# Graph attention, then three edge-conditioned message-passing layers with batch norm

A Trainium2 kernel in raw Bass, and a series of changes to it. Each change is traced through the code, then its result is given.

The 200000 edges are cut into 53 groups of 3840; the Vector engine ranks each edge inside its block of 128 nodes and writes a table row into `ridx`, and Pool scatters the edge attributes to `attr_table` by indirect DMA. Edges that find no slot go to rows from `TRASH` on and are handled later by runtime loops over left-over groups. The attention phase walks 49 blocks in 9 chunks each: PE gathers rows by one-hot matmuls, Vector and Scalar weigh them, PE sums them in PSUM bank 6, and `keep_block` copies each block into `sums`. After normalisation three layers add messages through PSUM bank 7 into `agg` and pass them through two products with batch norm. Hand-written semaphores order everything; on the Vector engine `link` increments `s_step` at an instruction's completion and waits for that count.

## The inputs

The reference program's inputs, by name, type and shape:

~~~text
x: float32 [6250, 128]
src: int32 [200000]
dst: int32 [200000]
edge_attr_128: float32 [200000, 128]
edge_weight: float32 [200000]
L0_gnn_W: float32 [128, 128]
L0_gnn_a: float32 [1, 256]
L1_gnn_W1: float32 [3, 128, 128]
L1_gnn_b1: float32 [3, 128]
L1_gnn_g_mlp: float32 [3, 128]
L1_gnn_be_mlp: float32 [3, 128]
L1_gnn_W2: float32 [3, 128, 128]
L1_gnn_b2: float32 [3, 128]
L1_gnn_g_out: float32 [3, 128]
L1_gnn_be_out: float32 [3, 128]
~~~

## The kernel

This version passes the check below. Parts that the changes do not touch are left out, as marked.

~~~python
from contextlib import ExitStack
import concourse.bass as bass
from concourse import mybir
ALU = mybir.AluOpType
ACT = mybir.ActivationFunctionType
AX = mybir.AxisListType
F32 = mybir.dt.float32
I32 = mybir.dt.int32
BF16 = mybir.dt.bfloat16
RED = bass.bass_isa.ReduceOp
P = 128
D = 128
NODES = 6250
EDGES = 200000
LAYERS = 3
BLOCKS = -(-NODES // P)
LAST = NODES - (BLOCKS - 1) * P
COLS = BLOCKS * P
CHUNK = 512
CHUNKS = -(-COLS // CHUNK)
BY_CHUNK = CHUNK // P
SPLIT_AT = CHUNKS // 2 * BY_CHUNK
HALVES = ((0, SPLIT_AT), (SPLIT_AT, BLOCKS))
WINDOW = 128
PARTS = 3
ROW = D + 2
SUM = D + 1
S1, S2 = D, D + 1
BY_BANK = CHUNK // ROW
FILLS = -(-BLOCKS // BY_BANK)
ATT_ROWS = 50 * P
AGG_COLS = 50 * P
LN_EPS = 1e-05
BN_EPS = 1e-05
ALPHA = 0.2
T = 30
GE = P * T
FULL = EDGES // GE
GROUPS = FULL + 1
TAIL = EDGES - FULL * GE
TAIL_AT = EDGES - GE
TAIL_T = (GE - TAIL) // P
TAIL_P = (GE - TAIL) % P
COLUMNS = GROUPS * T
SLOTS = P * BLOCKS
TRASH = GROUPS * SLOTS
FIELDS = 5
SORTED = 3 * BLOCKS
OH_T = T + 2
HALF_T = T // 2
A_TILES = 6
A_CHUNKS = -(-GROUPS // A_TILES)
A_SLOTS = 3
A_COL = ROW + 3
LEAD = 2
G_TILES = 7
G_CHUNKS = BLOCKS // G_TILES
G_HALVES = 2 * G_CHUNKS
BANKS = 7
G_LEAD = 3
FIRST = 4
STEP = 3
STEPS = T // STEP
NONE = GROUPS
FILL_SEMS = 6
FILL = 9
LOADS_FIRST = 32
LOADS_THEN = 80
assert 0 < TAIL < GE and TAIL_P == 64 and G_TILES * G_CHUNKS == BLOCKS and G_HALVES == 2 * BANKS and A_CHUNKS % A_SLOTS == 0
def build(nc, x, src, dst, edge_attr, edge_weight, W, a, W1, b1, g_mlp, be_mlp, W2, b2, g_out, be_out, out):
    ctx = ExitStack()
    with ctx:
        def sb(name, shape, dt=F32):
            return ctx.enter_context(nc.sbuf_tensor(name, shape, dt))
        def sem(name):
            return ctx.enter_context(nc.semaphore(name))
        att_rows = nc.dram_tensor("att_rows", (ATT_ROWS, PARTS * ROW), BF16).ap()
        h_rows = nc.dram_tensor("h_rows", (COLS, ROW), F32).ap()
        rows_by_block = nc.dram_tensor("rows_by_block", (BLOCKS, 2, GROUPS, P), BF16).ap()
        rows_by_group = nc.dram_tensor("rows_by_group", (GROUPS, BLOCKS, P), BF16).ap()
        attr_table = nc.dram_tensor("attr_by_slot", (TRASH + GE, D), F32).ap()
        gin_rows = [nc.dram_tensor(f"gin_rows{n}", (NODES, D), F32).ap() for n in range(LAYERS)]
        left_src = nc.dram_tensor("left_src", (P, (GROUPS + 1) * T), I32).ap()
        left_dst = nc.dram_tensor("left_dst", (P, (GROUPS + 1) * T), I32).ap()
        left_eid = nc.dram_tensor("left_eid", (P, (GROUPS + 1) * T), I32).ap()
        left_w = nc.dram_tensor("left_w", (P, (GROUPS + 1) * T), F32).ap()
        left_u = nc.dram_tensor("left_u", (P, (GROUPS + 1) * T), F32).ap()
# ... lines 88 to 95 left out
        ident = sb("ident", [P, P])
        ones = sb("ones", [P, P])
        tri = sb("tri", [P, P], BF16)
        iota_row = sb("iota_row", [P, P])
        iota_one = sb("iota_one", [P, P])
        lane_one = sb("lane_one", [P, 1])
        trash_row = sb("trash_row", [P, T], I32)
        shifts = sb("shifts", [P, BLOCKS])
        group_row = sb("group_row", [P, GROUPS])
        zeros = sb("zeros", [P, 392])
        stat = sb("stat", [P, 7, BLOCKS])
        ln = sb("ln", [P, BLOCKS, 6])
        ln_mv = sb("ln_mv", [P, BLOCKS, 2])
# ... lines 109 to 129 left out
        OVER, TOP = 92416, 229344
        assert nc.sbuf_base <= OVER
        def placed(name, shape, dt, at):
            size = (2 if dt == BF16 else 4)
            for n in shape[1:]:
                size *= n
            end = at + -(-size // 32) * 32
            assert OVER <= at and end <= TOP, (name, at, end)
            return nc.alloc_sbuf_tensor_at(name, shape, dt, offset=at), end
        SORTED_AT = TOP - 42528
# ... lines 140 to 206 left out
        ps = ctx.enter_context(nc.psum_tensor("ps", [P, 8, CHUNK], F32))
# ... lines 208 to 215 left out
        TURNS = {t: k * CHUNKS for k, t in enumerate(["att_in", "gin_in"] + [f"gin_out{n}" for n in range(LAYERS)])}
# ... lines 217 to 223 left out
        s_abuf = [sem(f"attr_loaded{n}") for n in range(2)]
        s_scat = [sem(f"attr_scattered{n}") for n in range(2)]
        s_flag, s_count, s_list, s_left = sem("left_flags"), sem("left_counted"), sem("left_listed"), sem("left_mask_stored")
        s_win = [sem(f"h_windows_loaded{n}") for n in range(A_SLOTS)]
        s_row = [sem(f"rows_loaded{n}") for n in range(A_CHUNKS)]
        s_thot, s_given, s_zl, s_ez, s_e = sem("turned_hot_ready"), sem("rows_given"), sem("leaky_ready"), sem("exp_ready"), sem("e_ready")
        s_shot, s_val, s_added, s_kept = sem("src_hot_ready"), sem("val_ready"), sem("val_summed"), sem("block_kept")
        s_z = sem("z_ready")
        s_own = sem("own_rows_loaded")
        s_elu, s_expm = sem("elu_in_ready"), sem("elu_exp_ready")
        s_la = {t: sem(f"left_{t}") for t in ("loaded", "gathered", "z", "zl", "ez", "e", "val", "hot", "win", "added", "done", "masked")}
        s_gin_row = [sem(f"gin_rows_stored{n}") for n in range(LAYERS)]
        s_lo, s_attr = [sem(f"src_rows_loaded{c}") for c in range(G_CHUNKS)], [sem(f"slot_attr_loaded{c}") for c in range(G_CHUNKS)]
        s_part, s_rest = sem("part_ready"), sem("rest_ready")
        s_sturned, s_gath, s_pre, s_msg, s_dhot = sem("src_turned_ready"), sem("rows_gathered"), sem("message_summed"), sem("message_ready"), sem("dst_hot_ready")
        s_used, s_agg = sem("message_used"), sem("window_added")
        s_lg = [{t: sem(f"gleft_{t}{n}") for t in ("loaded", "gathered", "raw", "msg", "hot", "win", "added", "done")} for n in range(LAYERS)]
        s_summed = sem("all_messages_summed")
        s_mm, s_mmk, s_mmv = sem("product"), sem("product_kept"), sem("product_kept_by_dve")
        s_bnv, s_bns, s_bnp, s_act = sem("bn_var"), sem("bn_std"), sem("bn_scale"), sem("normed_kept")
        s_out = sem("out_stored")
        s_pool = sem("pool_may_go")
        block = ctx.enter_context(nc.Block())
        def edge_columns(t):
            return t[0:FULL * GE].rearrange("(g p t) -> p g t", p=P, t=T)
        def rows_of(t, c):
            if c == CHUNKS - 1:
                return t[0:LAST, c * CHUNK:c * CHUNK + D]
            return t[:, c * CHUNK:(c + 1) * CHUNK].rearrange("p (b d) -> p b d", d=D)
        def width(c):
            return min(CHUNK, NODES - c * CHUNK)
        def blocks_of(c):
            return [(b, LAST if b == BLOCKS - 1 else P) for b in range(4 * c, min(4 * c + 4, BLOCKS))]
        def chunks_before(n, m):
            return (2 * n + m) * CHUNKS
        def kept_by_dve(m, c):
            return m == 1 and c % 3 != 1
        def wait_kept(eng, n, m, c):
            by_dve = kept_by_dve(m, c)
            count = sum(kept_by_dve(k, t) == by_dve for k in range(2) for t in range(CHUNKS)) * n
            count += sum(kept_by_dve(k, t) == by_dve for k in range(m + 1) for t in range(CHUNKS) if k < m or t <= c)
            eng.wait_ge(s_mmv if by_dve else s_mmk, count)
        PIECES = ((0, 25), (25, BLOCKS))
        def sums_of(begin, end):
            return sums[:, begin * SUM:end * SUM].rearrange("p (b c) -> p b c", c=SUM)
        loads = [(g, h * HALF_T, HALF_T) for g in range(FULL) for h in range(2)] + [(FULL, TAIL_T, T - TAIL_T)]
        def scattered(k):
            return 16 * sum(n for _, _, n in loads[k % 2:k + 1:2])
        def a_tiles(c):
            return min(A_TILES, GROUPS - c * A_TILES)
        def a_spans(c):
            n = a_tiles(c)
            return [(0, 2, 3)] if n == A_TILES else [(0, 1, 3), (1, 1, n - 3)]
        def given(slot, k):
            return ps[:, 2 * slot + k // 3, k % 3 * A_COL:(k % 3 + 1) * A_COL]
        def half_of(h):
            c, second = h // 2, h % 2
            first = c * G_TILES + (FIRST if second else 0)
            return first, (G_TILES - FIRST if second else FIRST), h % BANKS
        def window_at(reg):
            return nc.s_assert_within(reg, 0, NODES - 1, skip_runtime_bounds_check_because="a window begins at a destination")
        @block.sync
        def _(sp):
            def store_rows(to, ready, before, done):
                for c in range(CHUNKS):
                    sp.wait_ge(ready, before + c + 1)
                    rows = to[c * CHUNK:min((c + 1) * CHUNK, NODES)]
                    sp.dma_start(rows if c == CHUNKS - 1 else rows.rearrange("(b p) d -> p b d", p=P),
                                 rows_of(flat, c)).then_inc(done, 16)
# ... lines 293 to 359 left out
            def listed(t, g, most):
                return sp.value_load(t[0:1, g], min_val=0, max_val=most)
            def load_left(columns, done, freed):
                most = listed(rounds_i, slice(0, 1), GROUPS + 1)
                with sp.Fori(0, most) as j:
                    g, steps = listed(group_i, bass.ds(j, 1), GROUPS), listed(steps_i, bass.ds(j, 1), STEPS)
                    with sp.Fori(0, steps) as s:
                        sp.wait_ge(freed, STEPS * j + s + 1)
                        for to, of in columns:
                            sp.dma_start(to, of[:, bass.ds(g * T + s * STEP, STEP)]).then_inc(done, 16)
            load_left(((lidx[:, 0, :], left_src), (lidx[:, 1, :], left_dst), (lsm[:, 0, :], left_w), (lsm[:, 1, :], left_u)),
                      s_la["loaded"], s_la["done"])
            for k in range(LOADS_THEN, len(loads)):
                load_half(k)
            sp.wait_ge(s_kept, BLOCKS)
            sp.dma_start(own[:, :, :], h_rows.rearrange("(b p) c -> p b c", p=P)).then_inc(s_own, 16)
            store_rows(gin_rows[0], s_normed[1], 0, s_gin_row[0])
            slots = attr_table[0:TRASH].rearrange("(g p b) d -> g p (b d)", p=P, b=BLOCKS)
            sources = rows_by_group.rearrange("g b s -> g (b s)")
            def load_chunk(n, g, c):
                at = slice(g, g + 1) if isinstance(g, int) else bass.ds(g, 1)
                done = n * GROUPS + g
                sp.wait_ge(s_gath, G_HALVES * done + 2 * c + 2 - G_HALVES + G_HALVES)
                sp.dma_start(src_turned[:, c * G_TILES * P:(c + 1) * G_TILES * P],
                             sources[at, c * G_TILES * P:(c + 1) * G_TILES * P].rearrange("o e -> (o e)").partition_broadcast(P)).then_inc(s_lo[c], 16)
                sp.wait_ge(s_used, G_HALVES * done + 2 * c + 2 - G_HALVES + G_HALVES)
                sp.dma_start(attr[:, c * G_TILES:(c + 1) * G_TILES, :].rearrange("p b d -> p (b d)"),
                             slots[at, :, c * G_TILES * D:(c + 1) * G_TILES * D].rearrange("o p e -> (o p) e")).then_inc(s_attr[c], 16)
# ... lines 388 to 404 left out
        def _(pool):
# ... lines 406 to 409 left out
                               base=0, pattern=[[-1, P]], channel_multiplier=1)
            pool.affine_select(out=tri[:, :], in_=tri[:, :], compare_op=ALU.is_gt, fill=0.0,
                               base=0, pattern=[[1, P]], channel_multiplier=-1).then_inc(s_const, 1)
            pool.iota(iota_row[:, :], [[1, P]], base=0, channel_multiplier=0, allow_small_or_imprecise_dtypes=True)
            pool.iota(iota_one[:, :], [[1, P]], base=1, channel_multiplier=0, allow_small_or_imprecise_dtypes=True)
            pool.iota(lane_one[:, :], [[1, 1]], base=1, channel_multiplier=1, allow_small_or_imprecise_dtypes=True)
            pool.iota(trash_row[:, :], [[P, T]], base=TRASH, channel_multiplier=1)
            pool.iota(shifts[:, :], [[P, BLOCKS]], base=1, channel_multiplier=0, allow_small_or_imprecise_dtypes=True)
            pool.iota(less[:, :], [[1, 1]], base=-NONE, channel_multiplier=1, allow_small_or_imprecise_dtypes=True)
            pool.iota(group_row[:, :], [[SLOTS, GROUPS]], base=-BLOCKS - 1, channel_multiplier=0, allow_small_or_imprecise_dtypes=True)
            pool.iota(iota_b[:, :, :], [[1, BLOCKS], [0, T]], base=1, channel_multiplier=0, allow_small_or_imprecise_dtypes=True)
            pool.iota(iota_q[:, :, :], [[1, P], [0, T]], base=1, channel_multiplier=0,
                      allow_small_or_imprecise_dtypes=True).then_inc(s_const, 1)
            pool.wait_ge(s_extent, 1)
            pool.partition_all_reduce(gneg[:, :], dneg[:, :], P, RED.max).then_inc(s_extents, 1)
            pool.wait_ge(s_raw_used, 1)
            pool.iota(part_i[:, 0:FULL, :], [[GE, FULL], [1, T]], base=0, channel_multiplier=T)
            pool.iota(part_i[:, FULL, :], [[P, T]], base=TAIL_AT, channel_multiplier=1).then_inc(s_listed, 1)
            def scatter_half(k):
                g, t0, n = loads[k]
                pool.wait_ge(s_abuf[k % 2], 16 * (k // 2 + 1))
                pool.wait_ge(s_ridx, g + 1)
                if k % 2 == 0 and g % FILL == 0:
                    pool.wait_ge(s_fill[g // FILL], 16 * min(FILL, GROUPS - g))
                for t in range(n):
                    pool.indirect_dma_start(
                        out=attr_table, out_offset=bass.IndirectOffsetOnAxis(ap=ridx[:, g, t0 + t:t0 + t + 1], axis=0),
                        in_=abuf[:, k % 2, t, :], in_offset=None).then_inc(s_scat[k % 2], 16)
            def listed(t, g, most):
                return pool.value_load(t[0:1, g], min_val=0, max_val=most)
            def gather_left(gathers, ready, each, done):
                most = listed(rounds_i, slice(0, 1), GROUPS + 1)
                with pool.Fori(0, most) as j:
                    steps = listed(steps_i, bass.ds(j, 1), STEPS)
                    with pool.Fori(0, steps) as s:
                        pool.wait_ge(ready, 16 * each * (STEPS * j + s + 1))
                        pool.sem_inc(s_pool, 1)
                        for k in range(STEP):
                            for to, of, idx in gathers:
                                pool.indirect_dma_start(out=to[:, k, :], out_offset=None, in_=of,
                                                        in_offset=bass.IndirectOffsetOnAxis(ap=idx[:, k:k + 1], axis=0)).then_inc(done, 16)
            for k in range(LOADS_THEN):
                scatter_half(k)
# ... lines 453 to 483 left out
            def keep_base(g):
                act.wait_ge(s_base, g + 1)
                act.activation(blk_hot[g % 2][:, :, 1], ps[:, g % 2, 0:BLOCKS], ACT.Copy).then_inc(s_based, 1)
# ... lines 487 to 515 left out
            def load_rows(b, c):
                at = c * A_TILES * P
                n = a_tiles(c) * P
                of = rows_by_block.rearrange("b f g s -> b f (g s)")[slice(b, b + 1) if isinstance(b, int) else bass.ds(b, 1), :, at:at + n]
                act.dma_start(turned_hot[:, :, at:at + n], of.rearrange("o f e -> (o f) e").partition_broadcast(P)).then_inc(s_row[c], 16)
# ... lines 521 to 540 left out
            def listed(t, g, most):
                return act.value_load(t[0:1, g], min_val=0, max_val=most)
# ... lines 543 to 578 left out
                def message(g, h):
                    first, tiles, bank = half_of(h)
                    act.wait_ge(s_pre, G_HALVES * (n * GROUPS + g) + h + 1 + BANKS)
                    act.activation(attr[:, first:first + tiles, :], attr[:, first:first + tiles, :], ACT.Relu).then_inc(s_msg, 1)
# ... lines 583 to 589 left out
                def keep(m, c):
                    to, w = (flat, agg)[m], width(c)
                    act.wait_ge(s_mm, chunks_before(n, m) + c + 1)
                    act.activation(to[:, c * CHUNK:c * CHUNK + w], ps[:, 4 + c % 4, 0:w], ACT.Identity,
                                   bias=par[:, 3 * m, n:n + 1]).then_inc(s_mmk, 1)
                def normalise(m, c):
                    to, w = (flat, agg)[m], width(c)
                    act.activation(to[:, c * CHUNK:c * CHUNK + w], to[:, c * CHUNK:c * CHUNK + w],
                                   ACT.Identity if m == 1 and n == LAYERS - 1 else ACT.Relu,
                                   bias=bn_t[:, 5:6], scale=bn_t[:, 3:4]).then_inc(s_act, 1)
# ... lines 600 to 614 left out
        def _(vec):
            steps = [0]
            def link(ins):
                steps[0] += 1
                ins.then_inc(s_step, 1)
                vec.wait_ge(s_step, steps[0])
            def moments(begin, end):
                for b in range(begin, end):
                    ins = vec.bn_stats(ln[:, b, :], nodes[:, b, :])
                link(ins)
                for b in range(begin, end):
                    ins = vec.bn_aggr(ln_mv[:, b, :], ln[:, b, :])
                link(ins)
                vec.tensor_scalar(stat[:, 3, begin:end], ln_mv[:, begin:end, 1], LN_EPS, None, ALU.add).then_inc(s_var, 1)
# ... lines 629 to 693 left out
            def point_blocks(g):
                vec.tensor_tensor(blk_hot[g % 2][:, :, 2:OH_T], iota_b[:, :, :], hi_bf[:, g, :].unsqueeze(1).to_broadcast([P, BLOCKS, T]),
                                  ALU.is_equal).then_inc(s_blk, 1)
            def spread_fields(g):
                if g >= 2:
                    vec.wait_ge(s_perm, g - 1)
                vec.wait_ge(s_blk, g + 1)
                vec.tensor_tensor(field[g % 2][:, :, :].rearrange("p (f b) t -> p f b t", b=BLOCKS),
                                  blk_hot[g % 2][:, :, 2:OH_T].unsqueeze(1).to_broadcast([P, FIELDS, BLOCKS, T]),
                                  fld[:, :, g, :].unsqueeze(2).to_broadcast([P, FIELDS, BLOCKS, T]), ALU.mult).then_inc(s_fld, 1)
            def flat_of(t):
                return t[:, :, :].rearrange("p b t -> p (b t)")
            point_blocks(0)
            spread_fields(0)
            for g in range(GROUPS):
                vec.wait_ge(s_based, g + 1)
                vec.tensor_tensor_scan(flat_of(scan), flat_of(keep_mask), flat_of(blk_hot[g % 2]), 0.0, ALU.mult, ALU.add).then_inc(s_rank, 1)
                if g + 1 < GROUPS:
                    if g >= 1:
                        vec.wait_ge(s_base, g)
                    point_blocks(g + 1)
                vec.wait_ge(s_rank, 3 * g + 1)
                vec.tensor_tensor(scan[:, :, 2:OH_T], scan[:, :, 2:OH_T], blk_hot[g % 2][:, :, 2:OH_T], ALU.mult).then_inc(s_rank, 1)
                if g + 1 < GROUPS:
                    spread_fields(g + 1)
                vec.wait_ge(s_rank, 3 * g + 2)
                vec.tensor_reduce(rank[:, g, :], scan[:, :, 2:OH_T].rearrange("p b t -> p t b"), AX.X, ALU.add).then_inc(s_rank, 1)
                vec.wait_ge(s_rank, 3 * g + 3)
                if g >= 1:
                    vec.wait_ge(s_perm, g)
                vec.tensor_tensor(pos_hot[:, :, :], iota_q[:, :, :], rank[:, g, :].unsqueeze(1).to_broadcast([P, P, T]),
                                  ALU.is_equal).then_inc(s_pos, 1)
                vec.scalar_tensor_tensor(ridx[:, g, :], rank[:, g, :], float(BLOCKS), row_part[:, g, :], ALU.mult, ALU.add)
                link(vec.tensor_scalar(left_over[:, g, :], rank[:, g, :], P + 0.5, None, ALU.is_gt))
                link(vec.scalar_tensor_tensor(left_over[:, g, :], rank[:, g, :], 0.5, left_over[:, g, :], ALU.is_lt, ALU.max))
                vec.copy_predicated(ridx[:, g, :], left_over[:, g, :].bitcast(I32), trash_row[:, :]).then_inc(s_ridx, 1)
            vec.wait_ge(s_ridx, GROUPS)
            vec.memset(left_over[:, FULL, 0:TAIL_T], 0.0)
            link(vec.memset(left_over[0:TAIL_P, FULL, TAIL_T:TAIL_T + 1], 0.0))
            vec.tensor_reduce(flag[:, :], left_over[:, :, :], AX.X, ALU.max).then_inc(s_flag, 1)
            def turn_hot(b, c):
                at, n = c * A_TILES * P, a_tiles(c) * P
                vec.wait_ge(s_row[c], 16 * (b + 1))
                vec.tensor_scalar(turned_hot[:, :, at:at + n], turned_hot[:, :, at:at + n], lane_one[:, 0:1], None, ALU.is_equal).then_inc(s_thot, 1)
            def of_block(t, b, c):
                n = a_tiles(c)
                at = b * GROUPS + c * A_TILES
                return t[:, at:at + n] if isinstance(b, int) else t[:, bass.ds(at, n)]
            def keep_block(b):
                vec.wait_ge(s_added, A_CHUNKS * (b + 1) + A_SLOTS)
                to = sums[:, b * SUM:(b + 1) * SUM] if isinstance(b, int) else sums[:, bass.ds(b * SUM, SUM)]
                vec.tensor_copy(to, ps[:, 6, 0:SUM]).then_inc(s_kept, 1)
            def attend(b, c):
                k, n, slot = A_CHUNKS * b + c, a_tiles(c), c % A_SLOTS
                vec.wait_ge(s_given, k + 1)
                for bank, banks, tiles in a_spans(c):
                    of = ps[:, 2 * slot + bank:2 * slot + bank + banks, 0:tiles * A_COL].rearrange("p b (k c) -> p b k c", c=A_COL)[:, :, :, S2:A_COL]
                    to = z[:, 0, slot, 3 * bank:3 * bank + banks * tiles].rearrange("p (b k) -> p b k", k=tiles)
                    ins = vec.tensor_reduce(to, of, AX.X, ALU.add)
                ins.then_inc(s_z, 1)
                vec.wait_ge(s_added, k + 1)
                vec.tensor_tensor(src_hot[:, slot, 0:n, :], iota_one[:, :].unsqueeze(1).to_broadcast([P, n, P]),
                                  of_block(low_lo, b, c).unsqueeze(2).to_broadcast([P, n, P]), ALU.is_equal).then_inc(s_shot, 1)
                vec.wait_ge(s_z, k + 1)
                vec.scalar_tensor_tensor(z[:, 1, slot, 0:n], z[:, 0, slot, 0:n], ALPHA, z[:, 0, slot, 0:n], ALU.mult, ALU.max).then_inc(s_zl, 1)
            def weigh(b, c):
                k, n, slot = A_CHUNKS * b + c, a_tiles(c), c % A_SLOTS
                vec.wait_ge(s_ez, k + 1)
                vec.tensor_tensor(val[:, slot, 0:n, D], z[:, 2, slot, 0:n], of_block(low_w, b, c), ALU.mult).then_inc(s_e, 1)
            def block_of(b, more, first=False):
                for c in range(A_CHUNKS):
                    attend(b, c)
                    if c + LEAD < A_CHUNKS:
                        turn_hot(b, c + LEAD)
                    elif more:
                        turn_hot(b + 1, c + LEAD - A_CHUNKS)
                    weigh(b, c)
                    if c == 1 and not first:
                        keep_block(b - 1)
# ... lines 773 to 785 left out
            vec.tensor_scalar(places[0:GROUPS, :], iota_row[0:GROUPS, 0:GROUPS + 1], rank_of[0:GROUPS, 0:1], flag_of[0:GROUPS, 0:1],
                              ALU.is_equal, ALU.mult).then_inc(s_flag, 1)
            vec.wait_ge(s_count, 3)
            link(vec.tensor_scalar(group_i[:, :], ps[0:1, 7, 8:8 + GROUPS + 1], float(NONE), None, ALU.add))
            link(vec.tensor_scalar(list_f[:, 0, :], iota_row[0:1, 0:GROUPS + 1], left_n[:, 0:1], None, ALU.is_lt))
            vec.tensor_scalar(steps_i[:, :], list_f[:, 0, :], float(STEPS - 1), 1.0, ALU.mult, ALU.add)
            vec.tensor_scalar(windows_i[:, :], list_f[:, 0, :], float(BLOCKS - 1), 1.0, ALU.mult, ALU.add)
            vec.tensor_scalar(rounds_i[:, :], left_n[:, :], 1.0, None, ALU.add).then_inc(s_list, 1)
            with vec.Fori(1, BLOCKS - 1) as b:
                block_of(b, True)
            block_of(BLOCKS - 1, False)
            keep_block(BLOCKS - 1)
            def listed(t, g, most):
                return vec.value_load(t[0:1, g], min_val=0, max_val=most)
            vec.sem_inc(s_la["done"], 1)
            vec.wait_ge(s_list, 1)
            with vec.Fori(0, listed(rounds_i, slice(0, 1), GROUPS + 1)) as j:
                windows = listed(windows_i, bass.ds(j, 1), BLOCKS)
                with vec.Fori(0, listed(steps_i, bass.ds(j, 1), STEPS)) as s:
                    q = STEPS * j + s
                    vec.wait_ge(s_la["gathered"], 16 * 2 * STEP * (q + 1))
                    vec.tensor_tensor(lsm[:, 2, :], lx[:, :, S2], ly[:, :, S1], ALU.add).then_inc(s_la["z"], 1)
                    vec.wait_ge(s_la["loaded"], 16 * 4 * (q + 1))
                    vec.scalar_tensor_tensor(ly[:, 0, 0:STEP], lidx[:, 0, :], 1.0, lsm[:, 1, :], ALU.add, ALU.mult).then_inc(s_la["masked"], 1)
                    vec.wait_ge(s_la["z"], q + 1)
                    vec.scalar_tensor_tensor(lsm[:, 3, :], lsm[:, 2, :], ALPHA, lsm[:, 2, :], ALU.mult, ALU.max).then_inc(s_la["zl"], 1)
                    vec.wait_ge(s_la["ez"], q + 1)
                    vec.tensor_tensor(lx[:, :, D], lsm[:, 4, :], lsm[:, 0, :], ALU.mult).then_inc(s_la["e"], 1)
                    vec.wait_ge(s_la["e"], q + 1)
                    vec.tensor_tensor(lx[:, :, 0:D], lx[:, :, 0:D], lx[:, :, D:SUM].to_broadcast([P, STEP, D]), ALU.mult).then_inc(s_la["val"], 1)
                    with vec.Fori(0, windows) as w:
                        vec.wait_ge(s_la["masked"], q + 1)
                        vec.scalar_tensor_tensor(lhot[:, :, :], ly[:, 0, 0:STEP].unsqueeze(2).to_broadcast([P, STEP, P]), shifts[:, bass.ds(w, 1)],
                                                 iota_row[:, :].unsqueeze(1).to_broadcast([P, STEP, P]), ALU.subtract, ALU.is_equal).then_inc(s_la["hot"], 1)
                        vec.wait_ge(s_la["win"], BLOCKS * q + w + 1)
                        part = sums[:, bass.ds(w * SUM, SUM)]
                        vec.tensor_tensor(part, part, ps[:, 7, 0:SUM], ALU.add).then_inc(s_la["added"], 1)
                        vec.wait_ge(s_la["added"], BLOCKS * q + w + 1)
                    vec.sem_inc(s_la["done"], 1)
            def spread(t, begin, end):
                return t[:, begin:end].unsqueeze(2).to_broadcast([P, end - begin, D])
            vec.wait_ge(s_kept, BLOCKS + 1)
            vec.wait_ge(s_own, 16)
            for half, (begin, end) in enumerate(HALVES):
                rows = sums_of(begin, end)
                total = rows[:, :, D]
                link(vec.tensor_scalar(stat[:, 0, begin:end], total, 0.0, None, ALU.is_equal))
                vec.tensor_scalar(stat[:, 2, begin:end], stat[:, 0, begin:end], -1.0, 1.0, ALU.mult, ALU.add)
                link(vec.tensor_tensor(stat[:, 1, begin:end], total, stat[:, 0, begin:end], ALU.add))
                link(vec.reciprocal(stat[:, 3, begin:end], stat[:, 1, begin:end]))
                link(vec.tensor_tensor(stat[:, 2, begin:end], stat[:, 2, begin:end], stat[:, 3, begin:end], ALU.mult))
                link(vec.tensor_tensor(rows[:, :, 0:D], rows[:, :, 0:D], spread(stat[:, 2, :], begin, end), ALU.mult))
                for b in range(begin, end):
                    ins = vec.scalar_tensor_tensor(rows[:, b - begin, 0:D], own[:, b, 0:D], stat[:, 0, b:b + 1], rows[:, b - begin, 0:D],
                                                   ALU.mult, ALU.add)
                ins.then_inc(s_elu, 1)
                vec.wait_ge(s_elu, half + 1)
                link(vec.scalar_tensor_tensor(nodes[:, begin:end, :], rows[:, :, 0:D], 0.0, nodes[:, begin:end, :], ALU.max, ALU.add))
                vec.wait_ge(s_expm, half + 1)
                link(vec.tensor_scalar(own[:, begin:end, 0:D], own[:, begin:end, 0:D], 1.0, -1.0, ALU.min, ALU.add))
                link(vec.tensor_tensor(nodes[:, begin:end, :], nodes[:, begin:end, :], own[:, begin:end, 0:D], ALU.add))
                moments(begin, end)
                if half == 0:
                    vec.wait_ge(s_std, 2)
                    link(vec.reciprocal(stat[:, 5, begin:end], stat[:, 4, begin:end]))
                    vec.scalar_tensor_tensor(stat[:, 6, begin:end], ln_mv[:, begin:end, 0], -1.0, stat[:, 5, begin:end], ALU.mult,
                                             ALU.mult).then_inc(s_scaled, 1)
            vec.sem_inc(s_elu, 2)
            begin, end = HALVES[1]
# ... lines 855 to 858 left out
            for c in range(SPLIT_AT // BY_CHUNK, CHUNKS):
# ... lines 860 to 864 left out
                rows = flat[:, c * CHUNK:last * D]
                vec.tensor_scalar(rows, rows, 0.0, None, ALU.max).then_inc(s_normed[1], 1)
            vec.wait_ge(s_small, 128)
            vec.sem_inc(s_pre, BANKS)
# ... lines 869 to 871 left out
            for n in range(LAYERS):
# ... lines 873 to 878 left out
                def parts(c):
                    of = slice(c * G_TILES, (c + 1) * G_TILES)
                    vec.wait_ge(s_part, 2 * (G_CHUNKS * n + c) + 1)
                    vec.tensor_tensor(rest[:, of, :], rows[:, of, :], x_parts[:, 0, of, :], ALU.subtract).then_inc(s_rest, 1)
                def last_parts(c):
                    of = slice(c * G_TILES, (c + 1) * G_TILES)
                    vec.wait_ge(s_part, 2 * (G_CHUNKS * n + c) + 2)
                    vec.tensor_tensor(x_parts[:, 2, of, :], rest[:, of, :], x_parts[:, 1, of, :], ALU.subtract).then_inc(s_rest, 1)
# ... lines 887 to 889 left out
                def turn_sources(g, c):
                    of = src_turned[:, c * G_TILES * P:(c + 1) * G_TILES * P]
                    vec.wait_ge(s_lo[c], 16 * (n * GROUPS + g + 1))
                    vec.tensor_scalar(of, of, lane_one[:, 0:1], None, ALU.is_equal).then_inc(s_sturned, 1)
                def point_targets(g, c):
                    done = n * GROUPS + g
                    dl = dl_slot[:, :].rearrange("p (b g) -> p g b", g=GROUPS)
                    dl = dl[:, g:g + 1, c * G_TILES:(c + 1) * G_TILES] if isinstance(g, int) else dl[:, bass.ds(g, 1), c * G_TILES:(c + 1) * G_TILES]
                    vec.wait_ge(s_used, G_HALVES * done + 2 * c + 2)
                    vec.tensor_tensor(dst_hot[:, c, :, :], iota_one[:, :].unsqueeze(1).to_broadcast([P, G_TILES, P]),
                                      dl.rearrange("p o b -> p (o b)").unsqueeze(2).to_broadcast([P, G_TILES, P]), ALU.is_equal).then_inc(s_dhot, 1)
                def add_attributes(g, h):
                    done = n * GROUPS + g
                    first, tiles, bank = half_of(h)
                    if h % 2 == 0:
                        vec.wait_ge(s_attr[h // 2], 16 * (done + 1))
                    vec.wait_ge(s_gath, G_HALVES * done + h + 1 + G_HALVES)
                    vec.tensor_tensor(attr[:, first:first + tiles, :], ps[:, bank, 0:tiles * D].rearrange("p (b d) -> p b d", d=D),
                                      attr[:, first:first + tiles, :], ALU.add).then_inc(s_pre, 1)
                def add_window(g):
                    vec.wait_ge(s_used, G_HALVES * (n * GROUPS + g + 1) + G_HALVES)
                    base = vec.value_load(base_i[0:1, slice(g, g + 1) if isinstance(g, int) else bass.ds(g, 1)], min_val=0, max_val=NODES - 1)
                    part = agg[:, bass.ds(window_at(base), WINDOW)]
                    vec.tensor_tensor(part, part, ps[:, 7, 0:WINDOW], ALU.add).then_inc(s_agg, 1)
                def group_of(g, more, first=False):
                    for c in range(G_CHUNKS):
                        point_targets(g, c)
                        add_attributes(g, 2 * c)
                        add_attributes(g, 2 * c + 1)
                        if c + 2 < G_CHUNKS:
                            turn_sources(g, c + 2)
                        elif more:
                            turn_sources(g + 1, c + 2 - G_CHUNKS)
                        if c == 0 and not first:
                            add_window(g - 1)
# ... lines 925 to 933 left out
                vec.sem_inc(s_lg[n]["done"], 1)
                vec.wait_ge(s_agg, n * GROUPS + GROUPS + 1)
                with vec.Fori(0, listed(rounds_i, slice(0, 1), GROUPS + 1)) as j:
                    windows = listed(windows_i, bass.ds(j, 1), BLOCKS)
                    with vec.Fori(0, listed(steps_i, bass.ds(j, 1), STEPS)) as s:
                        q = STEPS * j + s
                        vec.wait_ge(s_lg[n]["gathered"], 16 * 2 * STEP * (q + 1))
                        vec.wait_ge(s_lg[n]["loaded"], 16 * 4 * (q + 1))
                        vec.scalar_tensor_tensor(gsm[:, 1, :], gidx[:, 1, :], 1.0, gsm[:, 0, :], ALU.add, ALU.mult)
                        vec.tensor_tensor(gx[:, :, :], gx[:, :, :], gy[:, :, :], ALU.add).then_inc(s_lg[n]["raw"], 1)
                        with vec.Fori(0, windows) as w:
                            vec.wait_ge(s_lg[n]["raw"], q + 1)
                            vec.scalar_tensor_tensor(ghot[:, :, :], gsm[:, 1, :].unsqueeze(2).to_broadcast([P, STEP, P]), shifts[:, bass.ds(w, 1)],
                                                     iota_row[:, :].unsqueeze(1).to_broadcast([P, STEP, P]), ALU.subtract,
                                                     ALU.is_equal).then_inc(s_lg[n]["hot"], 1)
                            vec.wait_ge(s_lg[n]["win"], BLOCKS * q + w + 1)
                            part = agg[:, bass.ds(w * P, P)]
                            vec.tensor_tensor(part, part, ps[:, 7, 0:P], ALU.add).then_inc(s_lg[n]["added"], 1)
                            vec.wait_ge(s_lg[n]["added"], BLOCKS * q + w + 1)
                        vec.sem_inc(s_lg[n]["done"], 1)
                vec.sem_inc(s_summed, 1)
                def keep(m, c):
                    to, w = (flat, agg)[m], width(c)
                    vec.wait_ge(s_mm, chunks_before(n, m) + c + 1)
                    vec.tensor_scalar(to[:, c * CHUNK:c * CHUNK + w], ps[:, 4 + c % 4, 0:w], par[:, 3 * m, n:n + 1], None,
                                      ALU.add).then_inc(s_mmv, 1)
                for m in range(2):
# ... lines 961 to 970 left out
                    link(vec.bn_aggr(bn_mv[:, :], bn[:, :, :].rearrange("p c s -> p (c s)")))
                    vec.tensor_scalar(bn_t[:, 0:1], bn_mv[:, 1:2], BN_EPS, None, ALU.add).then_inc(s_bnv, 1)
                    vec.wait_ge(s_bns, 2 * n + m + 1)
                    link(vec.reciprocal(bn_t[:, 2:3], bn_t[:, 1:2]))
# ... lines 975 to 988 left out
        def _(pe):
# ... lines 990 to 1014 left out
            def count_base(g):
                pe.wait_ge(s_blk, g + 1)
                if g >= 2:
                    pe.wait_ge(s_based, g - 1)
                for t in range(T):
                    ins = pe.matmul(ps[:, g % 2, 0:BLOCKS], tri[:, :], blk_hot[g % 2][:, :, 2 + t], start=(t == 0), stop=(t == T - 1))
                ins.then_inc(s_base, 1)
# ... lines 1022 to 1033 left out
            def turn_rows(g):
                pe.wait_ge(s_meta, g + 1)
                if g >= 2:
                    pe.wait_ge(s_rowc, g - 1)
                pe.transpose(ps[0:2 * BLOCKS, 4 + g % 2, 0:P], stage[g % 2][:, :], ident[:, :]).then_inc(s_rowt, 1)
# ... lines 1039 to 1047 left out
            def give(b, c):
                k, slot = A_CHUNKS * b + c, c % A_SLOTS
                pe.wait_ge(s_thot, k + 1)
                pe.wait_ge(s_win[c // A_SLOTS], 16 * sum(a_tiles(k) for k in range(A_CHUNKS) if k // A_SLOTS == c // A_SLOTS))
                pe.wait_ge(s_val, k + 1)
                s1_of = s1_parts[:, b * PARTS:(b + 1) * PARTS] if isinstance(b, int) else s1_parts[:, bass.ds(b * PARTS, PARTS)]
                for t in range(a_tiles(c)):
# ... lines 1055 to 1062 left out
            def sum_up(b, c):
                k, slot, n = A_CHUNKS * b + c, c % A_SLOTS, a_tiles(c)
                pe.wait_ge(s_val, k + 1 + A_SLOTS)
                pe.wait_ge(s_shot, k + 1)
                if c == 0:
                    pe.wait_ge(s_kept, b + 1)
                for t in range(n):
                    ins = pe.matmul(ps[:, 6, 0:SUM], src_hot[:, slot, t, :], val[:, slot, t, :],
                                    start=(c == 0 and t == 0), stop=(c == A_CHUNKS - 1 and t == n - 1))
                ins.then_inc(s_added, 1)
            def block_of(b, more):
                for c in range(A_CHUNKS):
                    if c + LEAD < A_CHUNKS:
                        give(b, c + LEAD)
                    elif more:
                        give(b + 1, c + LEAD - A_CHUNKS)
                    sum_up(b, c)
            for c in range(LEAD):
                give(0, c)
            pe.wait_ge(s_flag, 1)
            pe.matmul(ps[0:GROUPS, 7, 0:1], flag[:, :], ones[:, 0:1], start=True, stop=True).then_inc(s_count, 1)
            block_of(0, True)
            pe.wait_ge(s_flag, 2)
            pe.matmul(ps[0:GROUPS, 7, 2:3], tri[0:GROUPS, 0:GROUPS], flag_bf[0:GROUPS, :], start=True, stop=True)
            pe.matmul(ps[0:1, 7, 4:5], flag_of[0:GROUPS, :], ones[0:GROUPS, 0:1], start=True, stop=True).then_inc(s_count, 1)
            pe.wait_ge(s_flag, 3)
            pe.matmul(ps[0:1, 7, 8:8 + GROUPS + 1], less[0:GROUPS, :], places[0:GROUPS, :], start=True, stop=True).then_inc(s_count, 1)
            with pe.Fori(1, BLOCKS - 1) as b:
                block_of(b, True)
            block_of(BLOCKS - 1, False)
            def listed(t, g, most):
                return pe.value_load(t[0:1, g], min_val=0, max_val=most)
# ... lines 1095 to 1111 left out
            for n in range(LAYERS):
                pe.wait_ge(s_copied, TURNS["gin_in" if n == 0 else f"gin_out{n - 1}"] + CHUNKS)
                def gather(g, h):
                    done = n * GROUPS + g
                    first, tiles, bank = half_of(h)
                    if h % 2 == 0:
                        pe.wait_ge(s_sturned, G_CHUNKS * done + h // 2 + 1)
                    pe.wait_ge(s_pre, G_HALVES * done + h + 1)
                    if isinstance(g, int) and g == 0:
                        pe.wait_ge(s_rest, 2 * (G_CHUNKS * n + h // 2) + 2)
# ... lines 1122 to 1127 left out
                def sum_half(g, h):
                    done = n * GROUPS + g
                    first, tiles, bank = half_of(h)
                    pe.wait_ge(s_msg, G_HALVES * done + h + 1)
                    if h % 2 == 0:
                        pe.wait_ge(s_dhot, G_CHUNKS * done + h // 2 + 1)
                    if h == 0:
                        pe.wait_ge(s_agg, done + 1)
                    for k in range(tiles):
                        b = first + k
                        ins = pe.matmul(ps[:, 7, 0:WINDOW], attr[:, b, :], dst_hot[:, b // G_TILES, b % G_TILES, :],
                                        start=(b == 0), stop=(b == BLOCKS - 1))
                    ins.then_inc(s_used, 1)
                def group_of(g, more):
                    for h in range(G_HALVES):
                        if h + G_LEAD < G_HALVES:
                            gather(g, h + G_LEAD)
                        elif more:
                            gather(g + 1, h + G_LEAD - G_HALVES)
                        sum_half(g, h)
# ... lines 1148 to 1152 left out
                group_of(GROUPS - 1, False)
                pe.wait_ge(s_agg, (n + 1) * GROUPS + 1)
                sum_left(s_lg[n]["msg"], s_lg[n]["hot"], s_lg[n]["win"],
                         lambda k: pe.matmul(ps[:, 7, 0:P], gx[:, k, :], ghot[:, k, :], start=(k == 0), stop=(k == STEP - 1)))
                pe.wait_ge(s_summed, n + 1)
                pe.wait_ge(s_gin_row[n], 16 * CHUNKS)
                for m in range(2):
                    of, w_sb = (agg, W1_sb) if m == 0 else (flat, W2_sb)
                    for c in range(CHUNKS):
# ... lines 1162 to 1166 left out
                        pe.matmul(ps[:, 4 + c % 4, 0:w], w_sb[:, n, :], of[:, c * CHUNK:c * CHUNK + w],
                                  start=True, stop=True).then_inc(s_mm, 1)
                turn(f"gin_out{n}", lambda b, size, to: pe.transpose(to[0:size, :], agg[:, b * P:b * P + size], ident[:, :]), s_act,
                     chunks_before(n, 1))
_INS = ["x", "src", "dst", "edge_attr_128", "edge_weight", "L0_gnn_W", "L0_gnn_a", "L1_gnn_W1", "L1_gnn_b1",
        "L1_gnn_g_mlp", "L1_gnn_be_mlp", "L1_gnn_W2", "L1_gnn_b2", "L1_gnn_g_out", "L1_gnn_be_out"]
def kernel(**inputs):
# ... lines 1174 to 1179 left out
    for name in _INS:
        t = _np.ascontiguousarray(inputs[name])
        arrays[f"in_{name}"] = t
        args.append(nc.dram_tensor(f"in_{name}", t.shape, _mybir.dt.from_np(t.dtype), kind="ExternalInput").ap())
    args.append(nc.dram_tensor("out_nodes", (NODES, D), F32, kind="ExternalOutput").ap())
# ... lines 1185 to 1188 left out
~~~

## The check

Each version is built for the chip and then run in the instruction-level simulator with its race detector on. The run must end, and the outputs must be finite and agree with the reference within bounds. A version can fail by a data race (a PSUM bank conflict among them), a semaphore race, a deadlock, NaN or inf, wrong values, a read of memory that it has not written, or a refusal by the build. The simulator fills memory that was never written with NaN and refuses most reads of bytes that still belong to an earlier tile.

## Change 1, to the kernel above

~~~diff
--- before.py
+++ after.py
@@ -99,7 +99,7 @@
         iota_row = sb("iota_row", [P, P])
         iota_one = sb("iota_one", [P, P])
         lane_one = sb("lane_one", [P, 1])
-        trash_row = sb("trash_row", [P, T], I32)
+        trash_row = sb("trash_row", [P, 1])
         shifts = sb("shifts", [P, BLOCKS])
         group_row = sb("group_row", [P, GROUPS])
         zeros = sb("zeros", [P, 392])
@@ -413,7 +413,7 @@
             pool.iota(iota_row[:, :], [[1, P]], base=0, channel_multiplier=0, allow_small_or_imprecise_dtypes=True)
             pool.iota(iota_one[:, :], [[1, P]], base=1, channel_multiplier=0, allow_small_or_imprecise_dtypes=True)
             pool.iota(lane_one[:, :], [[1, 1]], base=1, channel_multiplier=1, allow_small_or_imprecise_dtypes=True)
-            pool.iota(trash_row[:, :], [[P, T]], base=TRASH, channel_multiplier=1)
+            pool.iota(trash_row[:, :], [[1, 1]], base=TRASH, channel_multiplier=1, allow_small_or_imprecise_dtypes=True)
             pool.iota(shifts[:, :], [[P, BLOCKS]], base=1, channel_multiplier=0, allow_small_or_imprecise_dtypes=True)
             pool.iota(less[:, :], [[1, 1]], base=-NONE, channel_multiplier=1, allow_small_or_imprecise_dtypes=True)
             pool.iota(group_row[:, :], [[SLOTS, GROUPS]], base=-BLOCKS - 1, channel_multiplier=0, allow_small_or_imprecise_dtypes=True)
@@ -723,11 +723,12 @@
                     vec.wait_ge(s_perm, g)
                 vec.tensor_tensor(pos_hot[:, :, :], iota_q[:, :, :], rank[:, g, :].unsqueeze(1).to_broadcast([P, P, T]),
                                   ALU.is_equal).then_inc(s_pos, 1)
-                vec.scalar_tensor_tensor(ridx[:, g, :], rank[:, g, :], float(BLOCKS), row_part[:, g, :], ALU.mult, ALU.add)
+                row = row_part[:, g, :]
+                vec.scalar_tensor_tensor(row, rank[:, g, :], float(BLOCKS), row, ALU.mult, ALU.add)
                 link(vec.tensor_scalar(left_over[:, g, :], rank[:, g, :], P + 0.5, None, ALU.is_gt))
                 link(vec.scalar_tensor_tensor(left_over[:, g, :], rank[:, g, :], 0.5, left_over[:, g, :], ALU.is_lt, ALU.max))
-                vec.copy_predicated(ridx[:, g, :], left_over[:, g, :].bitcast(I32), trash_row[:, :]).then_inc(s_ridx, 1)
-            vec.wait_ge(s_ridx, GROUPS)
+                link(vec.scalar_tensor_tensor(row, left_over[:, g, :], trash_row[:, 0:1], row, ALU.mult, ALU.max))
+                vec.tensor_scalar(ridx[:, g, :], row, trash_row[:, 0:1], None, ALU.min).then_inc(s_ridx, 1)
             vec.memset(left_over[:, FULL, 0:TAIL_T], 0.0)
             link(vec.memset(left_over[0:TAIL_P, FULL, TAIL_T:TAIL_T + 1], 0.0))
             vec.tensor_reduce(flag[:, :], left_over[:, :, :], AX.X, ALU.max).then_inc(s_flag, 1)
~~~

The change turns `trash_row` into one F32 column, computes the scatter index in place in `row_part` with a max and a min before writing `ridx`, and drops the wait on `s_ridx`. Two things are to be checked: whether every access to `left_over` in the group loop is complete before the memsets that follow, and whether the clamped `row` equals the slot index for kept edges and `trash_row` for left-over ones.

In each trip of `for g in range(GROUPS)` the slice `left_over[:, g, :]` is written by the `is_gt` instruction, rewritten by the `is_lt` one, and read by the new `ALU.mult, ALU.max` one. All three pass through `link`, so the Vector engine waits for each one's completion before it goes on. The last instruction of the trip, which writes `ridx[:, g, :]`, takes only `row` and `trash_row`. The removed wait covered `copy_predicated`, whose mask was `left_over`; with that reader gone, no access to `left_over` is open at the memsets. Pool still waits on `s_ridx`, one increment per group.

The sum in `row` is followed by two linked instructions on an in-order queue before it is read. For a kept edge `left_over` is 0, so the max is taken with 0 and leaves `row`, which lies in `attr_table[0:TRASH]`, 0 to 332415. The min with 332416 + p leaves it too. For a left-over edge the max gives 332416 + p or more and the min gives exactly that. All values are below 2^24, so fp32 holds them exactly.

Verdict: it passes the check.

Result: the version passed the check.

## Change 2, on top of change 1

This one passes the check and is taken as given; a later change starts from it.

~~~diff
--- before.py
+++ after.py
@@ -78,7 +78,7 @@
         h_rows = nc.dram_tensor("h_rows", (COLS, ROW), F32).ap()
         rows_by_block = nc.dram_tensor("rows_by_block", (BLOCKS, 2, GROUPS, P), BF16).ap()
         rows_by_group = nc.dram_tensor("rows_by_group", (GROUPS, BLOCKS, P), BF16).ap()
-        attr_table = nc.dram_tensor("attr_by_slot", (TRASH + GE, D), F32).ap()
+        attr_table = nc.dram_tensor("attr_by_slot", (TRASH + P, D), F32).ap()
         gin_rows = [nc.dram_tensor(f"gin_rows{n}", (NODES, D), F32).ap() for n in range(LAYERS)]
         left_src = nc.dram_tensor("left_src", (P, (GROUPS + 1) * T), I32).ap()
         left_dst = nc.dram_tensor("left_dst", (P, (GROUPS + 1) * T), I32).ap()
@@ -227,7 +227,7 @@
         s_win = [sem(f"h_windows_loaded{n}") for n in range(A_SLOTS)]
         s_row = [sem(f"rows_loaded{n}") for n in range(A_CHUNKS)]
         s_thot, s_given, s_zl, s_ez, s_e = sem("turned_hot_ready"), sem("rows_given"), sem("leaky_ready"), sem("exp_ready"), sem("e_ready")
-        s_shot, s_val, s_added, s_kept = sem("src_hot_ready"), sem("val_ready"), sem("val_summed"), sem("block_kept")
+        s_shot, s_val, s_added, s_sum, s_kept = sem("src_hot_ready"), sem("val_ready"), sem("val_summed"), sem("block_summed"), sem("block_kept")
         s_z = sem("z_ready")
         s_own = sem("own_rows_loaded")
         s_elu, s_expm = sem("elu_in_ready"), sem("elu_exp_ready")
~~~

## Change 3, on top of change 2

~~~diff
--- before.py
+++ after.py
@@ -231,13 +231,13 @@
         s_z = sem("z_ready")
         s_own = sem("own_rows_loaded")
         s_elu, s_expm = sem("elu_in_ready"), sem("elu_exp_ready")
-        s_la = {t: sem(f"left_{t}") for t in ("loaded", "gathered", "z", "zl", "ez", "e", "val", "hot", "win", "added", "done", "masked")}
+        s_la = {t: sem(f"left_{t}") for t in ("loaded", "gathered", "z", "zl", "ez", "e", "val", "hot", "win", "done", "masked")}
         s_gin_row = [sem(f"gin_rows_stored{n}") for n in range(LAYERS)]
         s_lo, s_attr = [sem(f"src_rows_loaded{c}") for c in range(G_CHUNKS)], [sem(f"slot_attr_loaded{c}") for c in range(G_CHUNKS)]
         s_part, s_rest = sem("part_ready"), sem("rest_ready")
         s_sturned, s_gath, s_pre, s_msg, s_dhot = sem("src_turned_ready"), sem("rows_gathered"), sem("message_summed"), sem("message_ready"), sem("dst_hot_ready")
-        s_used, s_agg = sem("message_used"), sem("window_added")
-        s_lg = [{t: sem(f"gleft_{t}{n}") for t in ("loaded", "gathered", "raw", "msg", "hot", "win", "added", "done")} for n in range(LAYERS)]
+        s_used, s_wsum, s_agg = sem("message_used"), sem("window_summed"), sem("window_added")
+        s_lg = [{t: sem(f"gleft_{t}{n}") for t in ("loaded", "gathered", "raw", "msg", "hot", "win", "done")} for n in range(LAYERS)]
         s_summed = sem("all_messages_summed")
         s_mm, s_mmk, s_mmv = sem("product"), sem("product_kept"), sem("product_kept_by_dve")
         s_bnv, s_bns, s_bnp, s_act = sem("bn_var"), sem("bn_std"), sem("bn_scale"), sem("normed_kept")
@@ -741,7 +741,7 @@
                 at = b * GROUPS + c * A_TILES
                 return t[:, at:at + n] if isinstance(b, int) else t[:, bass.ds(at, n)]
             def keep_block(b):
-                vec.wait_ge(s_added, A_CHUNKS * (b + 1) + A_SLOTS)
+                vec.wait_ge(s_sum, b + 1)
                 to = sums[:, b * SUM:(b + 1) * SUM] if isinstance(b, int) else sums[:, bass.ds(b * SUM, SUM)]
                 vec.tensor_copy(to, ps[:, 6, 0:SUM]).then_inc(s_kept, 1)
             def attend(b, c):
@@ -820,8 +820,7 @@
                                                  iota_row[:, :].unsqueeze(1).to_broadcast([P, STEP, P]), ALU.subtract, ALU.is_equal).then_inc(s_la["hot"], 1)
                         vec.wait_ge(s_la["win"], BLOCKS * q + w + 1)
                         part = sums[:, bass.ds(w * SUM, SUM)]
-                        vec.tensor_tensor(part, part, ps[:, 7, 0:SUM], ALU.add).then_inc(s_la["added"], 1)
-                        vec.wait_ge(s_la["added"], BLOCKS * q + w + 1)
+                        vec.tensor_tensor(part, part, ps[:, 7, 0:SUM], ALU.add)
                     vec.sem_inc(s_la["done"], 1)
             def spread(t, begin, end):
                 return t[:, begin:end].unsqueeze(2).to_broadcast([P, end - begin, D])
@@ -830,6 +829,10 @@
             for half, (begin, end) in enumerate(HALVES):
                 rows = sums_of(begin, end)
                 total = rows[:, :, D]
+                if half == 0:
+                    steps[0] += 1
+                    vec.sem_inc(s_step, 1)
+                    vec.wait_ge(s_step, steps[0])
                 link(vec.tensor_scalar(stat[:, 0, begin:end], total, 0.0, None, ALU.is_equal))
                 vec.tensor_scalar(stat[:, 2, begin:end], stat[:, 0, begin:end], -1.0, 1.0, ALU.mult, ALU.add)
                 link(vec.tensor_tensor(stat[:, 1, begin:end], total, stat[:, 0, begin:end], ALU.add))
@@ -908,7 +911,7 @@
                     vec.tensor_tensor(attr[:, first:first + tiles, :], ps[:, bank, 0:tiles * D].rearrange("p (b d) -> p b d", d=D),
                                       attr[:, first:first + tiles, :], ALU.add).then_inc(s_pre, 1)
                 def add_window(g):
-                    vec.wait_ge(s_used, G_HALVES * (n * GROUPS + g + 1) + G_HALVES)
+                    vec.wait_ge(s_wsum, n * GROUPS + g + 1)
                     base = vec.value_load(base_i[0:1, slice(g, g + 1) if isinstance(g, int) else bass.ds(g, 1)], min_val=0, max_val=NODES - 1)
                     part = agg[:, bass.ds(window_at(base), WINDOW)]
                     vec.tensor_tensor(part, part, ps[:, 7, 0:WINDOW], ALU.add).then_inc(s_agg, 1)
@@ -949,9 +952,11 @@
                                                      ALU.is_equal).then_inc(s_lg[n]["hot"], 1)
                             vec.wait_ge(s_lg[n]["win"], BLOCKS * q + w + 1)
                             part = agg[:, bass.ds(w * P, P)]
-                            vec.tensor_tensor(part, part, ps[:, 7, 0:P], ALU.add).then_inc(s_lg[n]["added"], 1)
-                            vec.wait_ge(s_lg[n]["added"], BLOCKS * q + w + 1)
+                            vec.tensor_tensor(part, part, ps[:, 7, 0:P], ALU.add)
                         vec.sem_inc(s_lg[n]["done"], 1)
+                steps[0] += 1
+                vec.sem_inc(s_step, 1)
+                vec.wait_ge(s_step, steps[0])
                 vec.sem_inc(s_summed, 1)
                 def keep(m, c):
                     to, w = (flat, agg)[m], width(c)
@@ -1071,6 +1076,9 @@
                     ins = pe.matmul(ps[:, 6, 0:SUM], src_hot[:, slot, t, :], val[:, slot, t, :],
                                     start=(c == 0 and t == 0), stop=(c == A_CHUNKS - 1 and t == n - 1))
                 ins.then_inc(s_added, 1)
+                if c == A_CHUNKS - 1:
+                    pe.wait_ge(s_added, k + 1 + A_SLOTS)
+                    pe.sem_inc(s_sum, 1)
             def block_of(b, more):
                 for c in range(A_CHUNKS):
                     if c + LEAD < A_CHUNKS:
@@ -1139,6 +1147,9 @@
                         ins = pe.matmul(ps[:, 7, 0:WINDOW], attr[:, b, :], dst_hot[:, b // G_TILES, b % G_TILES, :],
                                         start=(b == 0), stop=(b == BLOCKS - 1))
                     ins.then_inc(s_used, 1)
+                    if h == G_HALVES - 1:
+                        pe.wait_ge(s_used, G_HALVES * done + h + 1 + G_HALVES)
+                        pe.sem_inc(s_wsum, 1)
                 def group_of(g, more):
                     for h in range(G_HALVES):
                         if h + G_LEAD < G_HALVES:
~~~

The change has PE signal finished blocks and windows through `s_sum` and `s_wsum`, removes the `"added"` semaphores, and puts `s_step` increments with waits after the left-over loops. Two things are to be checked: whether each unsignalled add into `sums` or `agg` is complete before its result is next read, and whether `s_sum` and `s_wsum` rise only once the matmuls that `keep_block` and `add_window` depend on are complete.

The add into `part` of `sums` now carries no increment. Within the loop the following `lhot` instruction does: PE's matmul waits for it, and the Vector engine waits for `s_la["win"]`, so each add except the last has a completed later instruction behind it. The last add belongs to the closing round, where `list_f` is 0: one step, one window, `w` = 0, which writes columns 0 to 128 of `sums`.

After it stand only `sem_inc` instructions, waits for `s_kept` and `s_own`, which copies before the loop and a DMA raise, and the new wait on `s_step`. The Trainium skill's page "PSUM — Partial Sum Buffer" says that a sequencer instruction waits for earlier instructions to be dispatched, not completed. So `s_step` can reach `steps[0]` with the add still in flight, and the `is_equal` instruction reads `total`, whose block 0 entry is column 128. This is a data race on `sums`. The same gap before `s_summed` exposes `agg` to PE, but only in the layers, which come later.

PE's counts hold: it waits for `s_added` at 9(b + 1) + 3 and `s_used` at 14(done + 1) + 14, both attached to matmuls, before each `sem_inc`.

Verdict: it fails with a data race.

Result: the version failed with a data race.

~~~text
RaceCondition: Single-core race (core 0)
READ(sums) without proper synchronization with prior op WRITE(sums) which is DVE instruction #3104, but this READ is only synchronized with DVE instructions through #3103.
Prior Instruction I-10857 : DVE TensorTensor out=[dt.float32@sums_set:R[DVE_tmp_10862][[6321, 128], [1, 129]]] in=[dt.float32@sums_set:R[DVE_tmp_10862][[6321, 128], [1, 129]], dt.float32@ps_set+3584:[[4096, 128], [1, 129]]] op=AluOpType.add 
[cut]
~~~

## Change 4, on top of change 1

~~~diff
--- before.py
+++ after.py
@@ -99,7 +99,7 @@
         iota_row = sb("iota_row", [P, P])
         iota_one = sb("iota_one", [P, P])
         lane_one = sb("lane_one", [P, 1])
-        trash_row = sb("trash_row", [P, 1])
+        trash_row = sb("trash_row", [P, T], I32)
         shifts = sb("shifts", [P, BLOCKS])
         group_row = sb("group_row", [P, GROUPS])
         zeros = sb("zeros", [P, 392])
@@ -413,7 +413,7 @@
             pool.iota(iota_row[:, :], [[1, P]], base=0, channel_multiplier=0, allow_small_or_imprecise_dtypes=True)
             pool.iota(iota_one[:, :], [[1, P]], base=1, channel_multiplier=0, allow_small_or_imprecise_dtypes=True)
             pool.iota(lane_one[:, :], [[1, 1]], base=1, channel_multiplier=1, allow_small_or_imprecise_dtypes=True)
-            pool.iota(trash_row[:, :], [[1, 1]], base=TRASH, channel_multiplier=1, allow_small_or_imprecise_dtypes=True)
+            pool.iota(trash_row[:, :], [[P, T]], base=TRASH, channel_multiplier=1)
             pool.iota(shifts[:, :], [[P, BLOCKS]], base=1, channel_multiplier=0, allow_small_or_imprecise_dtypes=True)
             pool.iota(less[:, :], [[1, 1]], base=-NONE, channel_multiplier=1, allow_small_or_imprecise_dtypes=True)
             pool.iota(group_row[:, :], [[SLOTS, GROUPS]], base=-BLOCKS - 1, channel_multiplier=0, allow_small_or_imprecise_dtypes=True)
~~~

The change makes `trash_row` an I32 tile of `T` columns again, filled by the integer iota, while the index arithmetic goes on using `trash_row[:, 0:1]` as its scalar. Two things are to be checked: whether the build and the engine take an I32 scalar operand by its value beside the F32 `row`, and whether column 0 of `trash_row` holds `TRASH` plus the partition number.

`trash_row[:, 0:1]` is the only pointer scalar in each of the two instructions that use it: `vec.scalar_tensor_tensor(row, left_over[:, g, :], trash_row[:, 0:1], row, ALU.mult, ALU.max)` and the `ALU.min` that writes `ridx`. The rule that two pointer scalars share a dtype therefore does not arise. The Trainium skill's page on DVE scalar operands states that such a `[P, 1]` operand is read at its own dtype, int32 among those probed, and converted to fp32 on load, exactly up to 2^24. The largest value used is 332416 + 127 = 332543. The multiply by a `left_over` of 0 or 1, the max and the min thus work on the same numbers as with an F32 column.

The iota has pattern `[[P, T]]`, `base=TRASH` and `channel_multiplier=1`, so entry (p, t) is 332416 + 128t + p, written as integers into an I32 tile. At t = 0 that is `TRASH` + p. Columns 1 to 29 are written and not read. The table still has `TRASH + GE` rows, so every clamped index lies inside it.

Verdict: it passes the check.

Result: the version passed the check.

## Change 5, on top of change 1

~~~diff
--- before.py
+++ after.py
@@ -78,7 +78,7 @@
         h_rows = nc.dram_tensor("h_rows", (COLS, ROW), F32).ap()
         rows_by_block = nc.dram_tensor("rows_by_block", (BLOCKS, 2, GROUPS, P), BF16).ap()
         rows_by_group = nc.dram_tensor("rows_by_group", (GROUPS, BLOCKS, P), BF16).ap()
-        attr_table = nc.dram_tensor("attr_by_slot", (TRASH + GE, D), F32).ap()
+        attr_table = nc.dram_tensor("attr_by_slot", (TRASH + P, D), F32).ap()
         gin_rows = [nc.dram_tensor(f"gin_rows{n}", (NODES, D), F32).ap() for n in range(LAYERS)]
         left_src = nc.dram_tensor("left_src", (P, (GROUPS + 1) * T), I32).ap()
         left_dst = nc.dram_tensor("left_dst", (P, (GROUPS + 1) * T), I32).ap()
@@ -830,6 +830,10 @@
             for half, (begin, end) in enumerate(HALVES):
                 rows = sums_of(begin, end)
                 total = rows[:, :, D]
+                if half == 0:
+                    steps[0] += 1
+                    vec.sem_inc(s_step, 1)
+                    vec.wait_ge(s_step, steps[0])
                 link(vec.tensor_scalar(stat[:, 0, begin:end], total, 0.0, None, ALU.is_equal))
                 vec.tensor_scalar(stat[:, 2, begin:end], stat[:, 0, begin:end], -1.0, 1.0, ALU.mult, ALU.add)
                 link(vec.tensor_tensor(stat[:, 1, begin:end], total, stat[:, 0, begin:end], ALU.add))
~~~

The change shortens `attr_table` to `TRASH + P` rows and adds one `s_step` increment and wait on the Vector engine ahead of the first reads of `total`. Two things are to be checked: whether `s_step` and `steps[0]` stay equal there and at every later `link`, and whether every index in `ridx` that `scatter_half` uses stays below `TRASH + P`.

Every `link` adds 1 to `steps[0]` and one increment to `s_step`, then waits for that total, so none is outstanding when the inserted lines run. They stand in a Python loop under `if half == 0`, outside every `Fori`, and raise both counts by 1 once. The engine's own `sem_inc` meets the wait, and each later `link` still needs its own instruction to finish. `total` does not rest on this wait: each add into `sums` increments `s_la["added"]` and is followed by a wait for `BLOCKS * q + w + 1`, which is the number of adds issued so far.

`ridx[:, g, :]` is written by `ALU.min` against `trash_row[:, 0:1]`, which the iota fills with `TRASH` + p. The largest index is 332416 + 127 = 332543, and the table now has 332544 rows. The max before it, taken with 0 or `trash_row`, excludes negative indices. The write covers all 30 columns of all 53 groups, so `scatter_half` sees no other value. `slots` reads `attr_table[0:TRASH]`, which the shorter table still contains whole.

Verdict: it passes the check.

Result: the version passed the check.
